# A change to a kernel

A Trainium2 kernel in raw Bass. Each change is traced through the code before it is run; then its result is given, and at the end why.

## The inputs

From the reference program:

~~~python
kernel_name = 'mk_early_fusion_embed_d4_tok_img1024_r4_ca3ba5'
~~~

The reference program's inputs, by name, type and shape:

~~~text
x: float32 [16, 3, 96, 96]
x_txt: int32 [16, 32]
L0_tok_W: float32 [256, 768]
L0_tok_b: float32 [256]
L0_tok_cls_token: float32 [1, 1, 256]
L0_tok_pos_embedding: float32 [1, 37, 256]
L0_txt_emb: float32 [8000, 256]
L0_txt_pos_emb: float32 [1024, 256]
L0_txt_A_diag: float32 [4, 64]
L0_txt_B: float32 [4, 256, 64]
L0_txt_C: float32 [4, 64, 256]
L0_txt_D: float32 [4, 256, 256]
L0_txt_w1: float32 [4, 256, 1024]
L0_txt_b1: float32 [4, 1024]
L0_txt_w2: float32 [4, 1024, 256]
L0_txt_b2: float32 [4, 256]
L0_txt_ln1_s: float32 [4, 256]
L0_txt_ln1_b: float32 [4, 256]
L0_txt_ln2_s: float32 [4, 256]
L0_txt_ln2_b: float32 [4, 256]
L0_txt_lnf_s: float32 [256]
L0_txt_lnf_b: float32 [256]
L0_attn_norm_w: float32 [256]
L0_attn_norm_b: float32 [256]
L0_attn_in_proj_w: float32 [1024, 256]
L0_attn_conv_w: float32 [512, 1, 4]
L0_attn_conv_b: float32 [512]
L0_attn_x_proj_w: float32 [33, 512]
L0_attn_dt_w: float32 [512, 1]
L0_attn_dt_b: float32 [512]
L0_attn_A_log: float32 [512, 16]
L0_attn_D_skip: float32 [512]
L0_attn_out_proj_w: float32 [256, 512]
L0_ffn_router_w0: float32 [256, 32]
L0_ffn_wg0: float32 [32, 256, 128]
L0_ffn_wu0: float32 [32, 256, 128]
L0_ffn_wd0: float32 [32, 128, 256]
L0_ffn_router_w1: float32 [256, 32]
L0_ffn_wg1: float32 [32, 256, 128]
L0_ffn_wu1: float32 [32, 256, 128]
L0_ffn_wd1: float32 [32, 128, 256]
L1_attn_c_attn_w: float32 [256, 768]
L1_attn_c_attn_b: float32 [768]
L1_attn_c_proj_w: float32 [256, 256]
L1_attn_c_proj_b: float32 [256]
L1_ffn_fast_b: float32 [16, 16]
L1_ffn_w_fc: float32 [1024, 256]
L1_ffn_w_proj: float32 [256, 1024]
L1_ffn_u: float32 [1024, 16]
L1_ffn_v: float32 [16, 256]
L1_ffn_gate: float32 []
L2_attn_Wq_w: float32 [256, 256]
L2_attn_Wq_b: float32 [256]
L2_attn_Wk_w: float32 [256, 256]
L2_attn_Wk_b: float32 [256]
L2_attn_Wv_w: float32 [256, 256]
L2_attn_Wv_b: float32 [256]
L2_attn_Wo_w: float32 [256, 256]
L2_attn_Wo_b: float32 [256]
L2_ffn_ln_gamma: float32 [256]
L2_ffn_ln_beta: float32 [256]
L2_ffn_fc1_q: int32 [256, 1024]
L2_ffn_fc1_scales: float32 [2, 1024]
L2_ffn_fc1_bias: float32 [1024]
L2_ffn_fc2_q: int32 [1024, 256]
L2_ffn_fc2_scales: float32 [8, 256]
L2_ffn_fc2_bias: float32 [256]
L3_attn_Wq: float32 [256, 256]
L3_attn_bq: float32 [256]
L3_attn_Wk: float32 [256, 256]
L3_attn_bk: float32 [256]
L3_attn_Wv: float32 [256, 256]
L3_attn_bv: float32 [256]
L3_attn_Wo: float32 [256, 256]
L3_attn_bo: float32 [256]
L3_ffn_router_w: float32 [8, 256]
L3_ffn_w1: float32 [256, 2048]
L3_ffn_w2: float32 [2048, 256]
~~~

## The kernel

This version passes the check below. Parts that the changes do not touch are left out, as marked.

~~~python
from contextlib import ExitStack, contextmanager
import numpy as np
import concourse.bass as bass
from concourse import mybir
ALU = mybir.AluOpType
ACT = mybir.ActivationFunctionType
F32 = mybir.dt.float32
BF16 = mybir.dt.bfloat16
I32 = mybir.dt.int32
AX_X = mybir.AxisListType.X
P = 128
D = 256
KD = D // P
BATCH = 16
PATCHES = 36
TEXT = 32
SEQ = 1 + PATCHES + TEXT
N = BATCH * SEQ
NCH = 3
CW = N // NCH
CHUNKS = [(c * CW, CW) for c in range(NCH)]
BANK = 512
# ... lines 23 to 34 left out
NQT = 2 + NHARD
# ... lines 36 to 39 left out
TAKEN = -3e38
GATHER_SEM = 109
SEM0 = 110
# ... lines 43 to 49 stand in the diff
    ("dt_w", 4), ("dt_b", 4), ("D_skip", 4), ("conv_w", 16), ("A_log", 64), ("c_attn_b", 6), ("c_proj_b", 2),
    ("gate", 1), ("Wq_b", 2), ("Wk_b", 2), ("Wv_b", 2), ("Wo_b", 2), ("gamma", 2), ("beta", 2), ("fc1_b", 8),
    ("fc2_b", 2), ("bq", 2), ("bk", 2), ("bv", 2), ("bo", 2),
# ... lines 53 to 58 left out
def stage(nc, *names):
    with ExitStack() as held:
        sems = [held.enter_context(nc.semaphore(name=n, num=SEM0 + i)) for i, n in enumerate(names)]
        with nc.Block() as block:
            yield (block, *sems)
        nc.all_engine_barrier(sems_to_clear=range(SEM0, SEM0 + len(names)))
def linker(eng, sem, start=0):
    count = [0]
    def link(ins):
        count[0] += 1
        ins.then_inc(sem, 1)
        eng.wait_ge(sem, start + count[0])
    return link
class Mem:
    def __init__(self, nc, dram):
# ... lines 74 to 76 left out
        self.xn = sb("xn", [P, KD, N])
# ... lines 78 to 80 left out
        self.big1 = sb("big1", [P, 8, N])
        self.big2 = sb("big2", [P, 8, N])
# ... lines 83 to 86 left out
        self.ident = sb("ident", [P, P])
        self.small = sb("small", [P, 2048])
        self.parts = sb("parts", [P, 2, N], BF16)
        self.pick = sb("pick", [P, 32 * P], BF16)
        self.ident_bf = sb("ident_bf", [P, P], BF16)
        self.order = sb("order", [ROWT, E0])
        self.ps = nc.alloc_psum_tensor("ps", [P, 8 * BANK], F32)
# ... lines 94 to 97 left out
    def bank(self, b, n=BANK, rows=P):
        return self.ps[0:rows, b * BANK:b * BANK + n]
# ... lines 100 to 149 left out
def linear(nc, m, src, w, n_in, n_out, chunks, drain, on="scalar", rows=P):
    with stage(nc, "product_ready", "product_taken", "drain_step") as (block, product_ready, product_taken, drain_step):
# ... lines 152 to 163 left out
        def take(eng):
            link = linker(eng, drain_step)
            g = 0
            for j in range(n_out):
                for o, n in chunks:
                    eng.wait_ge(product_ready, g + 1)
                    drain(j, o, n, m.bank(g % 8, n, rows), link).then_inc(product_taken, 1)
# ... lines 171 to 179 left out
def load(nc, *pairs):
    with stage(nc, "landed_sp", "landed_act") as (block, landed_sp, landed_act):
        @block.sync
        def _(sp):
            for dst, src in pairs[0::2]:
                sp.dma_start(dst, src).then_inc(landed_sp, 16)
            sp.wait_ge(landed_sp, 16 * len(pairs[0::2]))
        @block.scalar
        def _(act):
            for dst, src in pairs[1::2]:
                act.dma_start(dst, src).then_inc(landed_act, 16)
            if pairs[1::2]:
                act.wait_ge(landed_act, 16 * len(pairs[1::2]))
# ... lines 193 to 198 stand in the diff
        @block.sync
        def _(sp):
            sp.dma_start(m.vec[:, :], d["vec"]).then_inc(landed, 16)
# ... lines 202 to 208 stand in the diff
            nc.vector.tensor_copy(m.pick[:, :], pick)
            nc.vector.tensor_copy(m.ident_bf[:, :], m.ident[:, :])
        @block.gpsimd
        def _(pool):
            nc.gpsimd.memset(m.eps[:, :], EPS)
            nc.gpsimd.memset(m.mean_w[:, :], 1.0 / D)
def patch_tokens(nc, m, d):
    kin = 6
    w = m.wa[:, 0:kin * D].rearrange("p (k n) -> p k n", k=kin)
# ... lines 218 to 222 left out
    half = BATCH // 2
    with stage(nc, "product_ready", "pos_ready", "step") as (block, product_ready, pos_ready, step):
        @block.tensor
        def _(pe):
            for j in range(KD):
                for c in range(2):
                    for k in range(kin):
                        ins = nc.tensor.matmul(m.bank(2 * j + c, half * PATCHES), w[:, k, j * P:j * P + P],
                                               patches[:, k, c * half * PATCHES:(c + 1) * half * PATCHES],
                                               start=k == 0, stop=k == kin - 1)
                    ins.then_inc(product_ready, 1)
        @block.vector
        def _(dve):
            for k in range(KD):
                nc.vector.tensor_scalar(pos[:, k, 1:37], pos[:, k, 1:37], m.v("tok_b", k), None,
                                        ALU.add).then_inc(pos_ready, 1)
                nc.vector.tensor_scalar(pos[:, k, 0:1], pos[:, k, 0:1], m.v("cls", k), None,
                                        ALU.add).then_inc(pos_ready, 1)
# ... lines 241 to 250 left out
def text_encoder(nc, m, d):
    nt = BATCH * TEXT
    flat1 = m.big1[:, :, :].rearrange("p a b -> p (a b)")
    x = flat1[:, 0:KD * nt].rearrange("p (k n) -> p k n", k=KD)
    xn = flat1[:, KD * nt:2 * KD * nt].rearrange("p (k n) -> p k n", k=KD)
    cen = flat1[:, 2 * KD * nt:3 * KD * nt].rearrange("p (k n) -> p k n", k=KD)
    sq = flat1[:, 3 * KD * nt:4 * KD * nt].rearrange("p (k n) -> p k n", k=KD)
    rows = flat1[:, 4 * KD * nt:6 * KD * nt].rearrange("p (j n) -> p j n", j=8)[:, 0:4, :]
    hid = m.big2[:, :, :].rearrange("p a b -> p (a b)")[:, 0:8 * nt].rearrange("p (k n) -> p k n", k=8)
    work = (cen, sq, m.small)
    idx = nc.alloc_sbuf_tensor("idx", [P, 4], I32)
# ... lines 262 to 265 left out
    gathered = nc.alloc_semaphore("gathered", num=GATHER_SEM)
# ... lines 267 to 281 left out
        def _(pool):
            pool.wait_ge(index_step, 3)
            for j in range(4):
                pool.indirect_dma_start(
                    rows[:, j, :], None, d["emb"], bass.IndirectOffsetOnAxis(ap=idx[:, j:j + 1], axis=0),
                ).then_inc(gathered, 16)
        @block.tensor
        def _(pe):
            pe.wait_ge(gathered, 64)
            for k in range(KD):
                for j in range(4):
                    ins = nc.tensor.transpose(m.bank(k)[:, j * P:j * P + P], rows[:, j, k * P:k * P + P],
                                              m.ident[:, :])
                ins.then_inc(turned, 1)
# ... lines 296 to 306 left out
    with nc.Fori(0, LAYERS) as layer:
# ... lines 308 to 310 left out
        with stage(nc, "input_ready", "decay_step", "scanned", "mixed") as (
                block, input_ready, decay_step, scanned, mixed):
            @block.scalar
            def _(act):
                nc.scalar.activation(a, m.lvec[0:STATE, L["A"]:L["A"] + 1], ACT.Sigmoid).then_inc(decay_step, 1)
# ... lines 316 to 330 left out
            def _(dve):
                dve.wait_ge(decay_step, 1)
                nc.vector.tensor_scalar(decay, fresh, a, None, ALU.mult).then_inc(decay_step, 1)
                dve.wait_ge(decay_step, 2)
                dve.wait_ge(input_ready, 1)
                nc.vector.tensor_tensor_scan(states, decay, m.bank(0, nt, STATE), 0.0, ALU.mult,
                                             ALU.add).then_inc(scanned, 1)
# ... lines 338 to 348 left out
def pieces(base, n):
    at = base
    while at < base + n:
        k = min(base + n, (at // BANK + 1) * BANK) - at
        yield at, at - base, k
        at += k
def selective_scan(nc, m, d):
    x2 = m.big2[:, 0:KD, :]
    xi, z = m.big1[:, 0:4, :], m.big1[:, 4:8, :]
    xc, delta = m.big2[:, 0:4, :], m.big2[:, 4:8, :]
    w_in = m.wa[:, 0:2048].rearrange("p (k n) -> p k n", k=KD)
    w_dt = m.wa[:, 2048:2560].rearrange("p (k n) -> p k n", k=4)
    w_bc = m.wa[:, 2560:3072].rearrange("p (k n) -> p k n", k=4)
    w_out = m.wa[:, 3072:4096].rearrange("p (k n) -> p k n", k=4)
    neg_a = m.small[:, 1200:1264]
# ... lines 364 to 368 left out
    with stage(nc, "conv_step", "conv_ready", "rates_ready") as (block, conv_step, conv_ready, rates_ready):
        @block.vector
        def _(dve):
            link = linker(dve, conv_step)
            for k in range(4):
                link(nc.vector.tensor_scalar(xc[:, k, :], xi[:, k, :], m.v("conv_w", 4 * k + 3), m.v("conv_b", k),
                                             ALU.mult, ALU.add))
                to = xc[:, k, :].rearrange("p (b t) -> p b t", t=SEQ)
# ... lines 377 to 386 left out
        def _(act):
            c = VEC["A_log"][0]
            nc.scalar.activation(neg_a, m.vec[:, c:c + 64], ACT.Exp).then_inc(rates_ready, 1)
            for k in range(4):
                act.wait_ge(conv_ready, k + 1)
                nc.scalar.activation(xc[:, k, :], xc[:, k, :], ACT.Silu)
            for k in range(4):
                nc.scalar.activation(z[:, k, :], z[:, k, :], ACT.Silu)
# ... lines 395 to 397 left out
        def _(pe):
            for c, (o, n) in enumerate(CHUNKS):
                for k in range(4):
                    ins = nc.tensor.matmul(m.bank(c, n), w_dt[:, k, :], xc[:, k, o:o + n], start=k == 0, stop=k == 3)
                ins.then_inc(dt_ready, 1)
# ... lines 403 to 419 left out
        def _(dve):
            for k in range(4):
                dve.wait_ge(log_ready, k + 1)
                nc.vector.scalar_tensor_tensor(out=delta[:, k, :], in0=delta[:, k, :], scalar=0.0,
                                               in1=m.s1[:, k % 2, :], op0=ALU.max, op1=ALU.add).then_inc(dt_taken, 1)
            dve.wait_ge(dt_taken, 4)
            for k in range(4):
                nc.vector.tensor_tensor(xi[:, k, :], delta[:, k, :], xc[:, k, :], ALU.mult)
# ... lines 428 to 444 left out
    for k in range(4):
        u = xi[:, k, :]
        with stage(nc, "cleared", "skip_ready", "b_ready", "c_ready", "c_taken", "summed", "decay_ready",
# ... lines 448 to 520 left out
            def _(dve):
# ... lines 522 to 525 left out
                def step(i, s, peeled=False):
# ... lines 527 to 534 left out
                    nc.vector.tensor_tensor_scan(state[s], decay[s], inflow, 0.0, ALU.mult,
                                                 ALU.add).then_inc(scanned, 1)
# ... lines 537 to 548 left out
def route(nc, m, groups, experts, w, sigmoid):
    g_all = NROWT * groups
    ne = groups * experts
# ... lines 552 to 554 left out
    sc, key, one, two, tmp = (tile3(i) for i in range(5))
    order = m.order[0:ROWT, E0 - experts:E0].unsqueeze(1).broadcast_to([ROWT, g_all, experts])
    red = [m.small[0:ROWT, 32 * i:32 * i + g_all].unsqueeze(2) for i in range(4)]
    wide = lambda a: a.broadcast_to([ROWT, g_all, experts])
    parts = m.big2[:, :, :].rearrange("p a b -> p (a b)")[0:ROWT, 0:g_all * 64].bitcast(BF16).rearrange(
        "p (g s) -> p g s", s=P)
    half = NROWT // 2
    with stage(nc, "logits_ready", "logits_taken", "exp_ready", "route_step", "parts_ready", "turned",
# ... lines 563 to 565 left out
        def _(pe):
            for t in range(NROWT):
                at = (t // half) * BANK + (t % half) * ne
                for k in range(KD):
# ... lines 570 to 575 stand in the diff
                    at = (2 + 2 * g) * 2 * BANK + (t // 11) * 2 * BANK + (t % 11) * ROWT
                    ins = nc.tensor.transpose(m.ps_bf[:, at:at + ROWT], parts[:, t * groups + g, :],
                                              m.ident_bf[0:ROWT, 0:ROWT])
                ins.then_inc(turned, 1)
        @block.scalar
# ... lines 581 to 586 stand in the diff
                nc.scalar.copy(m.parts[:, g, 0:11 * ROWT], m.ps_bf[:, base:base + 11 * ROWT])
                nc.scalar.copy(m.parts[:, g, 11 * ROWT:N], m.ps_bf[:, base + 2 * BANK:base + 2 * BANK + ROWT])
        @block.vector
# ... lines 590 to 596 stand in the diff
                                           m.ps[0:ROWT, b * BANK:b * BANK + cols_ // 2].rearrange(
                                               "p (g e) -> p g e", e=experts)))
            if sigmoid:
# ... lines 600 to 603 left out
            else:
                link(nc.vector.tensor_reduce(red[0].squeeze(2), sc, AX_X, ALU.max))
                tt(sc, sc, wide(red[0]), ALU.subtract).then_inc(logits_taken, 1)
# ... lines 607 to 610 left out
            def first_of_max(of, best, out):
                link(nc.vector.tensor_reduce(best.squeeze(2), of, AX_X, ALU.max))
                link(tt(key, of, wide(best), ALU.is_equal))
                link(tt(key, key, order, ALU.mult))
                link(nc.vector.tensor_reduce(red[3].squeeze(2), key, AX_X, ALU.max))
                link(tt(out, order, wide(red[3]), ALU.is_equal))
# ... lines 617 to 737 stand in the diff
        def _(pe):
            for b in range(BATCH):
                if b >= 4:
                    pe.wait_ge(rows_taken, b - 3)
                for k in range(KD):
                    ins = nc.tensor.matmul(m.bank(b % 4, D, SEQ), m.xn[:, k, b * SEQ:(b + 1) * SEQ], w_v(k),
                                           start=k == 0, stop=k == KD - 1)
                ins.then_inc(rows_ready, 1)
        @block.scalar
        def _(act):
            for b in range(BATCH):
                act.wait_ge(rows_ready, b + 1)
                nc.scalar.copy(v[:, b, :], m.bank(b % 4, D, SEQ)).then_inc(rows_taken, 1)
def attend(nc, m, mask_dram, v_bias, topk):
    q, k = m.big1[:, 0:2, :], m.big1[:, 2:4, :]
    flat1 = m.big1[:, :, :].rearrange("p a b -> p (a b)")
    v = flat1[0:SEQ, 4 * N:4 * N + BATCH * D].rearrange("p (b n) -> p b n", b=BATCH)
    flat2 = m.big2[:, :, :].rearrange("p a b -> p (a b)")
    used = [0]
# ... lines 757 to 772 left out
    wide = lambda a: a.unsqueeze(2).broadcast_to([P, NQT, SEQ])
    load(nc, (mask, mask_dram), (head_of, m.dram["head_of"]))
    steps, ROUND = 2 * BATCH, 4
    def value(i, r, more=0):
        return i * ROUND + (r + more)
    def wait(eng, sem, i, r, more):
        n = value(i, r, more)
        if not (isinstance(n, int) and n <= 0):
            eng.wait_ge(sem, n)
    def batch(i, r):
        return bass.ds((i * 2 + r // 2) * SEQ, SEQ)
    def rounds(eng, step):
# ... lines 785 to 794 left out
    def shifted_by(i, r, more):
        return i + (r + more) // ROUND, (r + more) % ROUND
# ... lines 797 to 824 left out
            def step(i, r):
                if has(i, r, 2):
                    set_out_queries(*shifted_by(i, r, 2))
                if has(i, r, 0):
                    set_out_values(i, r)
# ... lines 830 to 858 left out
            def step(i, r):
                if has(i, r, 2):
                    scores(*shifted_by(i, r, 2))
                if has(i, r, 0):
                    turn(i, r)
                if has(i, r, -1):
                    output(*shifted_by(i, r, -1))
# ... lines 866 to 888 left out
            def step(i, r):
                if has(i, r, 1):
                    exp(*shifted_by(i, r, 1))
                if has(i, r, 0):
                    take_turned(i, r)
                if has(i, r, -1):
                    take_output(*shifted_by(i, r, -1))
# ... lines 896 to 934 left out
            def step(i, r):
                if has(i, r, 0):
                    divide(i, r)
                if has(i, r, 2):
                    shift(*shifted_by(i, r, 2))
# ... lines 940 to 977 left out
def attention2(nc, m, d):
# ... lines 979 to 982 left out
    flat1 = m.big1[:, :, :].rearrange("p a b -> p (a b)")
# ... lines 984 to 986 left out
    flat2 = m.big2[:, :, :].rearrange("p a b -> p (a b)")
    G = 4
# ... lines 989 to 992 left out
    red = [flat2[0:SEQ, 2500 + 8 * g:2500 + 8 * g + G] for g in range(BATCH // G)]
    att = m.s3
    load(nc, (mask, d["mask2"]))
    with stage(nc, "scores_ready", "abs_ready", "step", "shifted", "exp_ready", "weights_ready", "turned",
               "turned_taken", "out_ready", "out_taken") as (
            block, scores_ready, abs_ready, step, shifted, exp_ready, weights_ready, turned, turned_taken, out_ready, out_taken):
        wide = lambda a: a.unsqueeze(2).broadcast_to([SEQ, G, SEQ])
# ... lines 1000 to 1028 left out
        def _(act):
# ... lines 1030 to 1035 left out
            for g in tiles:
                act.wait_ge(turned, g + 1)
                nc.scalar.copy(turned_sb[g], m.bank(4 + g % 2, W, SEQ)).then_inc(turned_taken, 1)
# ... lines 1039 to 1043 left out
        def _(dve):
            link = linker(dve, step)
            for g in tiles:
# ... lines 1047 to 1050 left out
                nc.vector.tensor_tensor(s, s, wide(red[g]), ALU.subtract).then_inc(shifted, 1)
            for g in tiles:
                dve.wait_ge(exp_ready, g + 1)
                s = score[g].rearrange("p (i n) -> p i n", i=G)
                link(nc.vector.tensor_reduce(red[g], s, AX_X, ALU.add))
# ... lines 1056 to 1062 stand in the diff
    inv = scale[:, tiles:2 * tiles]
    sc = scale[:, 0:tiles]
    with stage(nc, "step") as (block, step):
# ... lines 1066 to 1080 left out
def ternary_mlp(nc, m, d):
    flat1 = m.big1[:, :, :].rearrange("p a b -> p (a b)")
# ... lines 1083 to 1094 left out
    with stage(nc, "mid_ready", "mid_taken", "turned", "turned_taken") as (
            block, mid_ready, mid_taken, turned, turned_taken):
        @block.tensor
        def _(pe):
# ... lines 1099 to 1102 left out
            for k in range(KD):
                for c in range(2):
                    b = 2 + 2 * k + c
                    for i in range(4):
                        j = 4 * c + i
                        to = m.ps[:, b * BANK + i * P:b * BANK + (i + 1) * P]
# ... lines 1109 to 1112 left out
            for g in range(4):
                b = 2 + g
                pe.wait_ge(turned_taken, g + 1)
                for i in range(2):
                    for j in range(2):
                        k = 2 * g + i
                        to = m.ps[:, b * BANK + (2 * i + j) * P:b * BANK + (2 * i + j + 1) * P]
# ... lines 1120 to 1142 left out
    flat1 = m.big1[:, :, :].rearrange("p a b -> p (a b)")
# ... lines 1144 to 1150 left out
        def _(dve):
            for w, q, s in ((w1, raw[0], raw[2]), (w2, raw[1], raw[3])):
                nc.vector.scalar_tensor_tensor(out=w, in0=q.bitcast(I32), scalar=-128.0, in1=s, op0=ALU.add,
                                               op1=ALU.mult)
# ... lines 1155 to 1172 left out
    flat1 = m.big1[:, :, :].rearrange("p a b -> p (a b)")
    nf = 16
    units = [(c, f) for c in range(NCH) for f in range(nf)]
    squared = [flat1[:, i * CW:(i + 1) * CW] for i in range(2)]
    hidden = [flat1[:, (2 + i) * CW:(3 + i) * CW] for i in range(2)]
# ... lines 1178 to 1206 left out
        def _(act):
            for u in range(len(units)):
                act.wait_ge(up_ready, u + 1)
                if u >= 2:
                    act.wait_ge(hidden_ready, u - 1)
                nc.scalar.activation(squared[u % 2], m.bank(u % 2, CW), ACT.Relu).then_inc(relu_ready, 1)
                act.wait_ge(relu_ready, u + 1)
                nc.scalar.activation(squared[u % 2], squared[u % 2], ACT.Square).then_inc(square_ready, 1)
# ... lines 1215 to 1233 left out
def lay_out(i):
# ... lines 1235 to 1282 left out
    pick = np.zeros((P, 32, P), np.float32)
    for part in range(3):
        for e in range(32):
            pick[32 * part + e, e, :] = 1
    d["pick"] = pick.reshape(P, -1)
# ... lines 1288 to 1295 stand in the diff
    d["c_proj"] = rows_to_partitions(t("L1_attn_c_proj_w"))
    for name in ("Wq", "Wk", "Wv", "Wo"):
        d["L2" + name] = rows_to_partitions(t("L2_attn_%s_w" % name).T)
        d["L3" + name] = rows_to_partitions(t("L3_attn_%s" % name).T)
    query = np.concatenate([np.tile(np.arange(EASY), HPC), np.tile(np.arange(EASY, SEQ), HPC),
# ... lines 1301 to 1323 left out
def store(nc, m, out):
    with stage(nc, "stored") as (block, stored):
        @block.sync
        def _(sp):
            sp.dma_start(out, m.h[:, :, :].rearrange("p k n -> p (k n)")).then_inc(stored, 16)
            sp.wait_ge(stored, 16)
STAGES = ["patch_tokens", "text_encoder", "selective_scan", "mixture0", "attention1", "ternary_mlp", "attention2",
          "dequantised_mlp", "attention3", "mixture3"]
def build(nc, d, out):
    m = Mem(nc, d)
    setup(nc, m, d)
    patch_tokens(nc, m, d)
    text_encoder(nc, m, d)
    selective_scan(nc, m, d)
    mixture0(nc, m, d)
    attention1(nc, m, d)
    ternary_mlp(nc, m, d)
    attention2(nc, m, d)
    dequantised_mlp(nc, m, d)
# ... lines 1343 to 1345 left out
def kernel(**inputs):
# ... lines 1347 to 1355 left out
    got = np.asarray(r.results[0]["out"]).reshape(P, KD, BATCH, SEQ)
    return np.ascontiguousarray(got.transpose(2, 3, 1, 0)).reshape(BATCH, SEQ, D)
~~~

## The check

Each version is built for the chip and then run in the instruction-level simulator with its race detector on. The run must end, and the outputs must be finite and agree with the reference within bounds. A version can fail by a data race, a semaphore race, a deadlock, NaN or inf, wrong values, a read of memory that it has not written, or a refusal by the build. The simulator fills memory that was never written with NaN and refuses most reads of bytes that still belong to an earlier tile. The race detector takes semaphore waits and drains, with what follows from them, as order. Queue order serves between TensorE's matmuls and transposes, except in the row-tile case below; on another engine it does not order a compute instruction's write after an earlier compute instruction's read, whatever the distance. It also counts as data races, when nothing orders them, two engines on one PSUM bank and 32-partition quadrant, reads included; two matmuls from different row tiles of one tiling mode into one bank and quadrant; and two Pool instructions in which different Q7 cores both read or both write the same 16 partitions, the cores being counted from each operand's start partition. A wait on an engine's compute instruction covers its earlier compute instructions. Most reads of SBUF or PSUM bytes last written under another tensor's name are refused, padding included.

## Change 1, to the kernel above

~~~diff
--- before.py
+++ after.py
@@ -43,7 +43,13 @@
 TOPK = 32
 ROWT = 92
 NROWT = N // ROWT
+MAX_BLOCKS = 98
+MAX_ROUNDS = 25
+TABLE = 4 * (MAX_ROUNDS + 1)
 E0, E3 = 32, 8
+ROUTE_AT = {"tri": (0, ROWT, ROWT), "ones": (96, P, P), "iota": (224, P, ROWT), "token": (352, NROWT, ROWT),
+            "place": (364, 1, P)}
+ROUTE_CONSTS = 365
 VEC = {}
 for _name, _n in (
     ("tok_b", 2), ("cls", 2), ("lnf_s", 2), ("lnf_b", 2), ("norm_w", 2), ("norm_b", 2), ("conv_b", 4),
@@ -193,6 +199,15 @@
 def full(t):
     return lambda k, o, n: t[:, k, o:o + n]
 def setup(nc, m, d):
+    rc = nc.alloc_sbuf_tensor("route_consts", [P, ROUTE_CONSTS], F32)
+    m.route_consts = {name: rc[0:rows, c:c + n] for name, (c, n, rows) in ROUTE_AT.items()}
+    m.pair_idx = nc.alloc_sbuf_tensor("pair_idx", [ROWT, 4 * NROWT], I32)[:, :]
+    m.slot_token = nc.alloc_sbuf_tensor("slot_token", [P, TABLE], I32)[:, :]
+    m.block_expert = nc.alloc_sbuf_tensor("block_expert", [1, TABLE], I32)[:, :]
+    m.rounds = nc.alloc_sbuf_tensor("rounds", [1, 1], I32)[:, :]
+    m.block_idx = [nc.alloc_sbuf_tensor("block_idx%d" % i, [P, 1], I32)[:, :] for i in range(4)]
+    m.gathered = [nc.alloc_semaphore("gathered%d" % i, num=GATHER_SEM + 60 + i) for i in range(4)]
+    m.fetched = [nc.alloc_semaphore("fetched%d" % i, num=GATHER_SEM + 70 + i) for i in range(16)]
     m.eps = nc.alloc_sbuf_tensor("eps", [P, 1], F32)
     pick = m.big1[:, :, :].rearrange("p a b -> p (a b)")[:, 0:32 * P]
     with stage(nc, "landed") as (block, landed):
@@ -202,7 +217,8 @@
             sp.dma_start(m.ident[:, :], d["ident"]).then_inc(landed, 16)
             sp.dma_start(pick, d["pick"]).then_inc(landed, 16)
             sp.dma_start(m.order[:, :], d["order"]).then_inc(landed, 16)
-            sp.wait_ge(landed, 64)
+            sp.dma_start(rc[:, :], d["route_consts"]).then_inc(landed, 16)
+            sp.wait_ge(landed, 80)
         @block.vector
         def _(dve):
             dve.wait_ge(landed, 64)
@@ -570,6 +586,8 @@
                     ins = nc.tensor.matmul(m.ps[0:ROWT, at:at + ne], m.xn[:, k, t * ROWT:(t + 1) * ROWT],
                                            w[:, k, :], start=k == 0, stop=k == KD - 1)
             ins.then_inc(logits_ready, 1)
+            if not sigmoid:
+                return
             pe.wait_ge(parts_ready, 1)
             for g in range(groups):
                 for t in range(NROWT):
@@ -581,6 +599,8 @@
         def _(act):
             act.wait_ge(logits_taken, 1)
             nc.scalar.activation(sc, sc, ACT.Exp, scale=-1.0 if sigmoid else 1.0).then_inc(exp_ready, 1)
+            if not sigmoid:
+                return
             for g in range(groups):
                 act.wait_ge(turned, g + 1)
                 base = (2 + 2 * g) * 2 * BANK
@@ -590,7 +610,8 @@
         def _(dve):
             link = linker(dve, route_step)
             tt, ts = nc.vector.tensor_tensor, nc.vector.tensor_scalar
-            link(nc.vector.memset(parts, 0.0))
+            if sigmoid:
+                link(nc.vector.memset(parts, 0.0))
             dve.wait_ge(logits_ready, 1)
             for b in range(2):
                 link(nc.vector.tensor_copy(sc[:, b * (g_all // 2):(b + 1) * (g_all // 2), :],
@@ -617,121 +638,327 @@
             first_of_max(sc, red[0], one)
             link(nc.vector.scalar_tensor_tensor(out=tmp, in0=one, scalar=-4.0, in1=sc, op0=ALU.mult, op1=ALU.add))
             first_of_max(tmp, red[1], two)
+            if not sigmoid:
+                for r in red[0:2]:
+                    ts(r, r, 0.5, None, ALU.mult)
+                return
             link(tt(one, one, wide(red[0]), ALU.mult))
             link(tt(two, two, wide(red[1]), ALU.mult))
             link(tt(one, one, two, ALU.add))
-            if sigmoid:
-                link(tt(red[0], red[0], red[1], ALU.add))
-                link(ts(red[0], red[0], 1e-20, None, ALU.add))
-                link(nc.vector.reciprocal(red[0], red[0]))
-                link(tt(one, one, wide(red[0]), ALU.mult))
-            else:
-                link(ts(one, one, 0.5, None, ALU.mult))
+            link(tt(red[0], red[0], red[1], ALU.add))
+            link(ts(red[0], red[0], 1e-20, None, ALU.add))
+            link(nc.vector.reciprocal(red[0], red[0]))
+            link(tt(one, one, wide(red[0]), ALU.mult))
             for p in range(3):
                 part = parts[:, :, 32 * p:32 * p + experts]
                 link(nc.vector.tensor_copy(part, one))
                 if p < 2:
                     link(tt(one, one, part, ALU.subtract))
             nc.vector.engine_nop().then_inc(parts_ready, 1)
+FLOOR = 0.498046875
+MAGIC = 1.5 * 2.0 ** 23
 def mixture0(nc, m, d):
     wr = m.small[:, 1200:1200 + KD * 2 * E0].rearrange("p (k n) -> p k n", k=KD)
     load(nc, (wr, d["router"]))
     layernorm(nc, m, full(m.h), full(m.xn), CHUNKS)
     route(nc, m, 2, E0, wr, False)
-    per, groups = 4, 2
-    span = per * 768
-    units = [(g, c, e) for g in range(groups) for c in range(NCH) for e in range(per)]
-    nu = len(units)
-    w = [m.big1[:, :, :].rearrange("p a b -> p (a b)")[:, g * span:(g + 1) * span].rearrange(
-        "p (e n) -> p e n", e=per) for g in range(groups)]
+    blocks = dispatch(nc, m, d)
+    run_blocks(nc, m, d, blocks)
+    combine(nc, m, blocks)
+def dispatch(nc, m, d):
+    ne = 2 * E0
+    g_all = 2 * NROWT
+    wide_n = g_all * E0
+    flat1 = m.big1[:, :, :].rearrange("p a b -> p (a b)")
     flat2 = m.big2[:, :, :].rearrange("p a b -> p (a b)")
-    gated = [flat2[:, i * CW:(i + 1) * CW] for i in range(2)]
-    hidden = [flat2[:, (2 + i) * CW:(3 + i) * CW] for i in range(2)]
-    iters = E0 // per
-    with stage(nc, "weights_0", "weights_1", "gate_ready", "up_ready", "silu_ready", "hidden_step", "down_ready",
-               "sum_taken", "group_done") as (
-            block, weights_0, weights_1, gate_ready, up_ready, silu_ready, hidden_step, down_ready, sum_taken,
-            group_done):
-        weights = (weights_0, weights_1)
+    tile = lambda i, rows=ROWT: flat1[0:rows, i * 768:(i + 1) * 768]
+    one, two, both, slot, tmp = tile(2), tile(3), tile(1), tile(0), tile(4)
+    by_expert = lambda a: a.rearrange("p (t e) -> p t e", e=ne)
+    by_group = lambda a: a.rearrange("p (g e) -> p g e", e=E0)
+    before = flat1[:, 3840:3840 + wide_n]
+    c = m.route_consts
+    tri, ones, iota, token, place = c["tri"], c["ones"], c["iota"], c["token"], c["place"]
+    counts, n_blocks, ends, starts, hits = (flat1[:, 4700 + 64 * i:4764 + 64 * i] for i in range(5))
+    pair_slot, pair_block, pair_place = (flat1[0:ROWT, 5100 + 48 * i:5148 + 48 * i] for i in range(3))
+    expert_col = flat1[:, 5300:5301]
+    rounds_f = flat1[0:1, 5302:5303]
+    place_hot = [flat1[0:ROWT, 5400 + P * i:5400 + P * (i + 1)] for i in range(4)]
+    block_hot = [flat1[0:ROWT, 6000 + TABLE * i:6000 + TABLE * (i + 1)] for i in range(4)]
+    rows = flat2[0:ROWT, 0:NROWT * D].rearrange("p (t n) -> p t n", n=D)
+    x_rows = nc.dram_tensor("x_rows", (N, D), F32).ap()
+    y_rows = nc.dram_tensor("y_rows", (TABLE * P, D), F32).ap()
+    pair_idx = m.pair_idx
+    slot_token, block_expert, rounds = m.slot_token, m.block_expert, m.rounds
+    half = wide_n // 2
+    pairs = 2 * g_all
+    with stage(nc, "both_ready", "sums_ready", "step", "pairs_ready", "hot_ready", "hot_used", "table_ready",
+               "experts_ready", "experts_turned", "rows_turned", "rows_taken", "rows_stored") as (
+            block, both_ready, sums_ready, step, pairs_ready, hot_ready, hot_used, table_ready, experts_ready,
+            experts_turned, rows_turned, rows_taken, rows_stored):
+        @block.tensor
+        def _(pe):
+            pe.wait_ge(both_ready, 1)
+            for b in range(2):
+                nc.tensor.matmul(m.bank(b, half, ROWT), tri[0:ROWT, 0:ROWT], both[:, b * half:(b + 1) * half],
+                                 start=True, stop=True)
+                ins = nc.tensor.matmul(m.bank(2 + b, half), ones[0:ROWT, :], both[:, b * half:(b + 1) * half],
+                                       start=True, stop=True)
+            ins.then_inc(sums_ready, 1)
+            for t in range(NROWT):
+                if t >= 2:
+                    pe.wait_ge(rows_taken, t - 1)
+                for k in range(KD):
+                    ins = nc.tensor.transpose(m.ps[0:ROWT, (4 + t % 2) * BANK + k * P:(4 + t % 2) * BANK + (k + 1) * P],
+                                              m.xn[:, k, t * ROWT:(t + 1) * ROWT], m.ident[:, :])
+                ins.then_inc(rows_turned, 1)
+            pe.wait_ge(experts_ready, 1)
+            nc.tensor.transpose(m.ps[0:1, 7 * BANK:7 * BANK + TABLE], expert_col[0:TABLE, :],
+                                m.ident[0:TABLE, 0:TABLE]).then_inc(experts_turned, 1)
+            for a in range(pairs):
+                pe.wait_ge(hot_ready, 2 * (a + 1))
+                nc.tensor.matmul(m.ps[:, 6 * BANK:6 * BANK + TABLE], place_hot[a % 4], block_hot[a % 4],
+                                 start=a == 0, stop=a == pairs - 1).then_inc(hot_used, 1)
+        @block.scalar
+        def _(act):
+            for t in range(NROWT):
+                act.wait_ge(rows_turned, t + 1)
+                nc.scalar.copy(rows[:, t, :], m.bank(4 + t % 2, D, ROWT)).then_inc(rows_taken, 1)
         @block.sync
         def _(sp):
-            for g in range(groups):
-                sp.dma_start(w[g].rearrange("p e n -> p (e n)"), d["experts"][0, g]).then_inc(weights[g], 16)
-            with sp.Fori(1, iters) as i:
-                for g in range(groups):
-                    sp.wait_ge(group_done, groups * (i - 1) + g + 1)
-                    sp.dma_start(w[g].rearrange("p e n -> p (e n)"), d["experts"][i, g]).then_inc(weights[g], 16)
+            sp.wait_ge(rows_taken, NROWT)
+            sp.dma_start(x_rows.rearrange("(t p) n -> p t n", p=ROWT), rows).then_inc(rows_stored, 16)
+            sp.wait_ge(rows_stored, 16)
+        @block.vector
+        def _(dve):
+            link = linker(dve, step)
+            tt, ts = nc.vector.tensor_tensor, nc.vector.tensor_scalar
+            tt(both, one, two, ALU.add).then_inc(both_ready, 1)
+            link(nc.vector.memset(before[:, 0:ne], 0.0))
+            dve.wait_ge(sums_ready, 1)
+            per_bank = NROWT // 2
+            for t in range(NROWT):
+                total = m.ps[:, (2 + t // per_bank) * BANK + (t % per_bank) * ne:][:, 0:ne]
+                out = counts if t == NROWT - 1 else before[:, (t + 1) * ne:(t + 2) * ne]
+                link(tt(out, before[:, t * ne:(t + 1) * ne], total, ALU.add))
+            link(ts(n_blocks, counts, 1.0 / P, (P - 1.0) / P - FLOOR, ALU.mult, ALU.add))
+            link(ts(n_blocks, n_blocks, MAGIC, -MAGIC, ALU.add, ALU.add))
+            link(nc.vector.tensor_tensor_scan(ends, ones[:, 0:ne], n_blocks, 0.0, ALU.mult, ALU.add))
+            link(tt(starts, ends, n_blocks, ALU.subtract))
+            link(ts(hits, ends, place, None, ALU.is_le))
+            link(nc.vector.tensor_reduce(expert_col, hits, AX_X, ALU.add))
+            ts(expert_col, expert_col, ne - 1.0, None, ALU.min).then_inc(experts_ready, 1)
+            link(ts(rounds_f, ends[0:1, ne - 1:ne], 0.25, 0.75 - 0.375, ALU.mult, ALU.add))
+            link(ts(rounds_f, rounds_f, MAGIC, -MAGIC, ALU.add, ALU.add))
+            link(nc.vector.tensor_copy(rounds, rounds_f))
+            link(ts(starts, starts, float(P), None, ALU.mult))
+            for b in range(2):
+                link(tt(slot[:, b * half:(b + 1) * half], before[0:ROWT, b * half:(b + 1) * half],
+                        m.bank(b, half, ROWT), ALU.add))
+            link(tt(by_expert(slot), by_expert(slot),
+                    starts[0:ROWT, :].unsqueeze(1).broadcast_to([ROWT, NROWT, ne]), ALU.add))
+            for i, pick in enumerate((one, two)):
+                link(tt(tmp, pick, slot, ALU.mult))
+                link(nc.vector.tensor_reduce(pair_slot[:, i * g_all:(i + 1) * g_all], by_group(tmp), AX_X, ALU.add))
+            link(nc.vector.tensor_copy(pair_idx, pair_slot))
+            link(ts(pair_block, pair_slot, 1.0 / P, -FLOOR, ALU.mult, ALU.add))
+            link(ts(pair_block, pair_block, MAGIC, -MAGIC, ALU.add, ALU.add))
+            link(nc.vector.scalar_tensor_tensor(out=pair_place, in0=pair_block, scalar=-float(P), in1=pair_slot,
+                                                op0=ALU.mult, op1=ALU.add))
+            dve.wait_ge(experts_turned, 1)
+            link(nc.vector.tensor_copy(block_expert, m.ps[0:1, 7 * BANK:7 * BANK + TABLE]))
+            for a in range(pairs):
+                if a >= 4:
+                    dve.wait_ge(hot_used, a - 3)
+                t = (a % g_all) // 2
+                ts(place_hot[a % 4], iota[:, 0:P], pair_place[:, a:a + 1], None, ALU.is_equal).then_inc(hot_ready, 1)
+                ts(block_hot[a % 4], iota[:, 0:TABLE], pair_block[:, a:a + 1], token[:, t:t + 1], ALU.is_equal,
+                   ALU.mult).then_inc(hot_ready, 1)
+            dve.wait_ge(hot_used, pairs)
+            nc.vector.tensor_copy(slot_token, m.ps[:, 6 * BANK:6 * BANK + TABLE])
+    return x_rows, y_rows, pair_idx, slot_token, block_expert, rounds
+def run_blocks(nc, m, d, blocks):
+    x_rows, y_rows, _, slot_token, block_expert, rounds = blocks
+    ROUND = 4
+    flat1 = m.big1[:, :, :].rearrange("p a b -> p (a b)")
+    flat2 = m.big2[:, :, :].rearrange("p a b -> p (a b)")
+    w = [flat1[:, i * 768:(i + 1) * 768] for i in range(ROUND)]
+    xr = [flat1[:, 3072 + i * D:3072 + (i + 1) * D] for i in range(ROUND)]
+    xt = [flat1[:, 4096 + i * D:4096 + (i + 1) * D] for i in range(ROUND)]
+    gated = [flat2[:, i * P:(i + 1) * P] for i in range(ROUND)]
+    hidden = [flat2[:, 512 + i * P:512 + (i + 1) * P] for i in range(ROUND)]
+    y = [flat2[:, 1024 + i * D:1024 + (i + 1) * D] for i in range(ROUND)]
+    idx = m.block_idx
+    gathered = m.gathered
+    experts = d["experts"]
+    def value(i, r, more=0):
+        return i * ROUND + (r + more)
+    def wait(eng, sem, i, r, more):
+        n = value(i, r, more)
+        if not (isinstance(n, int) and n <= 0):
+            eng.wait_ge(sem, n)
+    def shifted_by(i, r, more):
+        return i + (r + more) // ROUND, (r + more) % ROUND
+    def all_rounds(eng, step, lead):
+        for t in range(-lead, ROUND):
+            step(t // ROUND, t % ROUND)
+        n = eng.value_load(rounds, min_val=2, max_val=MAX_ROUNDS)
+        with eng.Fori(1, n) as i:
+            for r in range(ROUND):
+                step(i, r)
+        return n
+    with stage(nc, "weights_0", "weights_1", "weights_2", "weights_3", "stored_0", "stored_1", "stored_2", "stored_3",
+               "index_ready", "rows_turned", "xt_ready", "gate_ready", "silu_ready", "hidden_ready", "down_ready",
+               "y_ready") as (
+            block, weights_0, weights_1, weights_2, weights_3, stored_0, stored_1, stored_2, stored_3, index_ready,
+            rows_turned, xt_ready, gate_ready, silu_ready, hidden_ready, down_ready, y_ready):
+        weights = (weights_0, weights_1, weights_2, weights_3)
+        stored = (stored_0, stored_1, stored_2, stored_3)
+        @block.sync
+        def _(sp):
+            def load_expert(i, r):
+                wait(sp, down_ready, i, r, 1 - ROUND)
+                e = sp.value_load(block_expert[0:1, bass.ds(value(i, r), 1)], min_val=0, max_val=2 * E0 - 1)
+                sp.dma_start(w[r], experts[bass.ds(e, 1)].squeeze(0)).then_inc(weights[r], 16)
+            def step(i, r):
+                n = value(i, r)
+                if not isinstance(n, int) or n >= 0:
+                    wait(sp, y_ready, i, r, 1)
+                    sp.dma_start(y_rows[bass.ds(n * P, P), :], y[r]).then_inc(stored[r], 16)
+                load_expert(*shifted_by(i, r, ROUND))
+            n = all_rounds(sp, step, ROUND)
+            for r in range(ROUND):
+                sp.wait_ge(stored[r], n * 16)
+                sp.wait_ge(weights[r], n * 16 + 16)
+        @block.gpsimd
+        def _(pool):
+            def gather(i, r):
+                wait(pool, rows_turned, i, r, 1 - ROUND)
+                nc.gpsimd.tensor_copy(idx[r], slot_token[:, bass.ds(value(i, r), 1)]).then_inc(index_ready, 1)
+                wait(pool, index_ready, i, r, 1)
+                pool.indirect_dma_start(xr[r], None, x_rows, bass.IndirectOffsetOnAxis(ap=idx[r], axis=0)).then_inc(
+                    gathered[r], 16)
+            def step(i, r):
+                gather(*shifted_by(i, r, ROUND))
+            n = all_rounds(pool, step, ROUND)
+            for r in range(ROUND):
+                pool.wait_ge(gathered[r], n * 16 + 16)
         @block.tensor
         def _(pe):
-            def first(i, u):
-                g, c, e = units[u]
-                o = c * CW
-                if c == 0 and e == 0:
-                    pe.wait_ge(weights[g], 16 * (i + 1))
-                if u >= 2:
-                    pe.wait_ge(hidden_step, 2 * (nu * i + u - 1))
-                b = u % 2
+            def turn(i, r):
+                pe.wait_ge(gathered[r], i * 16 + 16)
+                wait(pe, xt_ready, i, r, -1)
                 for k in range(KD):
-                    ins = nc.tensor.matmul(m.bank(b, CW), w[g][:, e, k * P:k * P + P], m.xn[:, k, o:o + CW],
-                                           start=k == 0, stop=k == KD - 1)
+                    to = (r % 2) * BANK + k * P
+                    ins = nc.tensor.transpose(m.ps[:, to:to + P], xr[r][:, k * P:(k + 1) * P], m.ident[:, :])
+                ins.then_inc(rows_turned, 1)
+            def gate_up(i, r):
+                pe.wait_ge(weights[r], i * 16 + 16)
+                wait(pe, xt_ready, i, r, 1)
+                wait(pe, hidden_ready, i, r, -1)
+                for half in range(2):
+                    to = (2 + r % 2) * BANK + half * P
+                    for k in range(KD):
+                        ins = nc.tensor.matmul(m.ps[:, to:to + P], w[r][:, half * D + k * P:half * D + (k + 1) * P],
+                                               xt[r][:, k * P:(k + 1) * P], start=k == 0, stop=k == KD - 1)
                 ins.then_inc(gate_ready, 1)
-                for k in range(KD):
-                    nc.tensor.matmul(m.bank(2 + b, CW), w[g][:, e, 256 + k * P:256 + k * P + P],
-                                     m.xn[:, k, o:o + CW], start=k == 0, stop=k == KD - 1)
-                nc.tensor.matmul(m.bank(4 + b, CW), m.pick[:, bass.ds((i * per + e) * P, P)],
-                                 m.parts[:, g, o:o + CW], start=True, stop=True).then_inc(up_ready, 1)
-            def down(i, u):
-                g, c, e = units[u]
-                pe.wait_ge(hidden_step, 2 * (nu * i + u + 1))
-                if e == 0 and not (isinstance(i, int) and u == 0):
-                    pe.wait_ge(sum_taken, KD * (nu // per) * i + KD * (u // per))
-                for j in range(KD):
-                    ins = nc.tensor.matmul(m.bank(6 + j, CW), w[g][:, e, 512 + j * P:512 + j * P + P],
-                                           hidden[u % 2], start=e == 0, stop=e == per - 1)
-                if e == per - 1:
-                    ins.then_inc(down_ready, 1)
-                    if c == NCH - 1:
-                        pe.wait_ge(down_ready, nu // per * i + u // per + 1)
-                        pe.sem_inc(group_done, 1)
-            def experts_of(i):
-                first(i, 0)
-                for u in range(nu):
-                    if u + 1 < nu:
-                        first(i, u + 1)
-                    down(i, u)
-            experts_of(0)
-            with pe.Fori(1, iters) as i:
-                experts_of(i)
+            def down(i, r):
+                wait(pe, hidden_ready, i, r, 1)
+                wait(pe, y_ready, i, r, -1)
+                nc.tensor.matmul(m.bank(4 + r % 2, D), hidden[r], w[r][:, 2 * D:3 * D], start=True,
+                                 stop=True).then_inc(down_ready, 1)
+            def step(i, r):
+                turn(*shifted_by(i, r, 2))
+                n = value(i, r, 1)
+                if not isinstance(n, int) or n >= 0:
+                    gate_up(*shifted_by(i, r, 1))
+                n = value(i, r)
+                if not isinstance(n, int) or n >= 0:
+                    down(i, r)
+            all_rounds(pe, step, 2)
         @block.scalar
         def _(act):
-            with act.Fori(0, iters) as i:
-                for u in range(nu):
-                    act.wait_ge(gate_ready, nu * i + u + 1)
-                    if u >= 2:
-                        act.wait_ge(hidden_step, 2 * (nu * i + u - 1))
-                    nc.scalar.activation(gated[u % 2], m.bank(u % 2, CW), ACT.Silu).then_inc(silu_ready, 1)
+            def step(i, r):
+                n = value(i, r, 1)
+                if not isinstance(n, int) or n >= 0:
+                    i1, r1 = shifted_by(i, r, 1)
+                    wait(act, gate_ready, i1, r1, 1)
+                    wait(act, hidden_ready, i1, r1, 1 - ROUND)
+                    nc.scalar.activation(gated[r1], m.ps[:, (2 + r1 % 2) * BANK:(2 + r1 % 2) * BANK + P],
+                                         ACT.Silu).then_inc(silu_ready, 1)
+                n = value(i, r)
+                if not isinstance(n, int) or n >= 0:
+                    wait(act, down_ready, i, r, 1)
+                    if not isinstance(i, int) or i >= 1:
+                        act.wait_ge(stored[r], i * 16)
+                    nc.scalar.copy(y[r], m.bank(4 + r % 2, D)).then_inc(y_ready, 1)
+            all_rounds(act, step, 1)
         @block.vector
         def _(dve):
-            def take_sum(i, s):
-                g, c, _ = units[s * per]
-                dve.wait_ge(down_ready, nu // per * i + s + 1)
-                for j in range(KD):
-                    out = m.h[:, j, c * CW:(c + 1) * CW]
-                    nc.vector.tensor_tensor(out, out, m.bank(6 + j, CW), ALU.add).then_inc(sum_taken, 1)
-            with dve.Fori(0, iters) as i:
-                for u in range(nu):
-                    g, c, e = units[u]
-                    dve.wait_ge(silu_ready, nu * i + u + 1)
-                    dve.wait_ge(up_ready, nu * i + u + 1)
-                    nc.vector.tensor_tensor(gated[u % 2], gated[u % 2], m.bank(2 + u % 2, CW),
-                                            ALU.mult).then_inc(hidden_step, 1)
-                    dve.wait_ge(hidden_step, 2 * (nu * i + u) + 1)
-                    nc.vector.tensor_tensor(hidden[u % 2], gated[u % 2], m.bank(4 + u % 2, CW),
-                                            ALU.mult).then_inc(hidden_step, 1)
-                    if e == 0 and u:
-                        take_sum(i, u // per - 1)
-                take_sum(i, nu // per - 1)
-                dve.wait_ge(sum_taken, KD * (nu // per) * (i + 1))
+            def step(i, r):
+                i2, r2 = shifted_by(i, r, 2)
+                wait(dve, rows_turned, i2, r2, 1)
+                wait(dve, gate_ready, i2, r2, 1 - ROUND)
+                nc.vector.tensor_copy(xt[r2], m.bank(r2 % 2, D)).then_inc(xt_ready, 1)
+                n = value(i, r, 1)
+                if not isinstance(n, int) or n >= 0:
+                    i1, r1 = shifted_by(i, r, 1)
+                    wait(dve, silu_ready, i1, r1, 1)
+                    wait(dve, down_ready, i1, r1, 1 - ROUND)
+                    at = (2 + r1 % 2) * BANK + P
+                    nc.vector.tensor_tensor(hidden[r1], gated[r1], m.ps[:, at:at + P], ALU.mult).then_inc(
+                        hidden_ready, 1)
+            all_rounds(dve, step, 2)
+def combine(nc, m, blocks):
+    _, y_rows, pair_idx, _, _, _ = blocks
+    g_all = 2 * NROWT
+    flat2 = m.big2[:, :, :].rearrange("p a b -> p (a b)")
+    ring = 16
+    got = [flat2[0:ROWT, i * D:(i + 1) * D] for i in range(ring)]
+    diag = [flat2[0:ROWT, ring * D + i * P:ring * D + i * P + ROWT] for i in range(8)]
+    weight = [m.small[0:ROWT, 32 * i:32 * i + g_all] for i in range(2)]
+    order = [(t, choice * g_all + 2 * t + g) for t in range(NROWT) for choice in range(2) for g in range(2)]
+    with stage(nc, "diag_ready", "used", "sum_taken") as (block, diag_ready, used, sum_taken):
+        @block.gpsimd
+        def _(pool):
+            for n, (_, a) in enumerate(order):
+                if n >= ring:
+                    pool.wait_ge(used, n - ring + 1)
+                pool.indirect_dma_start(got[n % ring], None, y_rows, bass.IndirectOffsetOnAxis(
+                    ap=pair_idx[:, a:a + 1], axis=0)).then_inc(m.fetched[n % ring], 16)
+        @block.vector
+        def _(dve):
+            def diagonal(n):
+                a = order[n][1]
+                if n >= 8:
+                    dve.wait_ge(used, n - 7)
+                nc.vector.tensor_scalar(diag[n % 8], m.ident[0:ROWT, 0:ROWT],
+                                        weight[a // g_all][:, a % g_all:a % g_all + 1], None,
+                                        ALU.mult).then_inc(diag_ready, 1)
+            for n in range(4):
+                diagonal(n)
+            for t in range(NROWT):
+                if t + 1 < NROWT:
+                    for n in range(4 * t + 4, 4 * t + 8):
+                        diagonal(n)
+                dve.wait_ge(used, 4 * (t + 1))
+                out = m.h[:, :, t * ROWT:(t + 1) * ROWT]
+                nc.vector.tensor_tensor(out, out, m.ps[:, (t % 2) * BANK:(t % 2) * BANK + KD * ROWT].rearrange(
+                    "p (k n) -> p k n", k=KD), ALU.add).then_inc(sum_taken, 1)
+        @block.tensor
+        def _(pe):
+            for t in range(NROWT):
+                if t >= 2:
+                    pe.wait_ge(sum_taken, t - 1)
+                for q in range(4):
+                    n = 4 * t + q
+                    pe.wait_ge(m.fetched[n % ring], 16 * (n // ring + 1))
+                    pe.wait_ge(diag_ready, n + 1)
+                    for k in range(KD):
+                        to = (t % 2) * BANK + k * ROWT
+                        ins = nc.tensor.matmul(m.ps[:, to:to + ROWT], got[n % ring][:, k * P:(k + 1) * P],
+                                               diag[n % 8], start=q == 0 and k == 0, stop=q == 3,
+                                               skip_group_check=True)
+                    ins.then_inc(used, 1)
 def value_rows(nc, m, w_v, v):
     with stage(nc, "rows_ready", "rows_taken") as (block, rows_ready, rows_taken):
         @block.tensor
@@ -1056,7 +1283,6 @@
                 link(nc.vector.reciprocal(red[g], red[g]))
                 nc.vector.tensor_tensor(s, s, wide(red[g]), ALU.mult).then_inc(weights_ready, 1)
     project(nc, m, w_o, lambda j: m.v("Wo_b", j))
-MAGIC = 1.5 * 2.0 ** 23
 def ternary(nc, m, w, tmp, scale, width):
     tiles = w.shape[1]
     wide = lambda a: a.unsqueeze(2).broadcast_to([P, tiles, width])
@@ -1288,8 +1514,14 @@
     d["router"] = rows_to_partitions(np.concatenate([t("L0_ffn_router_w0"), t("L0_ffn_router_w1")], axis=1))
     experts = [np.concatenate([rows_to_partitions(t("L0_ffn_wg%d" % g)), rows_to_partitions(t("L0_ffn_wu%d" % g)),
                                t("L0_ffn_wd%d" % g)], axis=2) for g in range(2)]
-    d["experts"] = np.ascontiguousarray(
-        np.stack(experts).reshape(2, 8, 4, P, 768).transpose(1, 0, 3, 2, 4).reshape(8, 2, P, 4 * 768))
+    d["experts"] = np.concatenate(experts, axis=0)
+    rc = np.zeros((P, ROUTE_CONSTS), f)
+    rc[:ROWT, 0:ROWT] = np.triu(np.ones((ROWT, ROWT), f), 1)
+    rc[:, 96:224] = 1
+    rc[:, 224:352] = np.arange(P)
+    rc[:, 352:364] = np.arange(NROWT)[None, :] * ROWT + np.arange(P)[:, None]
+    rc[:, 364] = np.arange(P)
+    d["route_consts"] = rc
     order = np.tile(np.arange(E0, 0, -1, dtype=f), (ROWT, 1))
     d["order"] = order
     d["c_attn"] = rows_to_partitions(t("L1_attn_c_attn_w"))
~~~

### Trace

1. Hunks in order.
   - Constants: MAX_BLOCKS, MAX_ROUNDS, TABLE = 104, ROUTE_AT, ROUTE_CONSTS = 365.
   - `setup`: new SBUF tensors (`route_consts`, `pair_idx`, `slot_token`, `block_expert`, `rounds`, four `block_idx`), semaphores 169-172 and 179-194.
   - `setup` stage: a fifth DMA on `landed`; SP's wait becomes 80.
   - `route`: early returns for `not sigmoid` on PE, ACT, DVE; scaling of `red[0:2]` by 0.5.
   - `mixture0`: replaced by `dispatch` (banks 0-7, big1, big2), `run_blocks` (banks 0-5, 17 stage semaphores) and `combine` (banks 0-1).
   - MAGIC moves up; host `experts` becomes [64, P, 768]; `route_consts` is filled.

2. The `setup` stage. SP issues five DMAs on one semaphore: `vec`, `ident`, `pick`, `order`, `rc`, each `.then_inc(landed, 16)`. Total 80, and `sp.wait_ge(landed, 80)` fits. The DVE line is context and still reads `dve.wait_ge(landed, 64)`. Next come `tensor_copy(m.pick[:, :], pick)` and `tensor_copy(m.ident_bf[:, :], m.ident[:, :])`. In the version before, four DMAs made 64 the full total. Question: does 64 of 80 still imply that `pick` and `ident` landed? Four whole DMAs out of five reach 64, for example `vec`, `ident`, `order` and `rc` with `pick` outstanding. Partial engine counts of all five can reach it too. One queue might be thought to rescue this. The Trainium skill's DMA page states that completion is not FIFO per issuing engine, and that two DMAs in flight sharing a semaphore can meet a wait meant for the earlier one. Nothing else in the stage orders DVE after the `pick` DMA: SP's wait for 80 is on SP, and the stage barrier comes after the copies. So this wait can be met by different increments, and the copy of `pick` may overlap its load. Finding; the rest is checked for anything met earlier.

3. `route` with `sigmoid` False. PE returns after `logits_ready`, ACT after `exp_ready`, DVE after the scaling. The removed waits (`parts_ready`, `turned`) go with their removed producers. `red[0]` and `red[1]` were written by linked reduces, so the scaling reads finished data. They lie in `m.small` columns 0-23 and 32-55, which `combine` reads as `weight`; nothing between writes them.

4. `dispatch` sizes: N = 1104, NROWT = 12, g_all = 24, wide_n = 768, half = 384. Regions of big1: tiles 0-3839, `before` 3840-4607, five 64-wide tables 4700-5019, pair tables 5100-5243, `place_hot` 5400-5911, `block_hot` 6000-6415, inside 8832. Banks: prefix in 0,1, totals in 2,3, row transposes in 4,5, table in 6, expert row in 7. DVE reads 0-3 after `sums_ready`; ACT alone reads 4,5, and PE returns to bank 4 at t=2 only after `rows_taken` 1. No two engines share a bank unordered.

5. `dispatch` arithmetic. Block count is round(count/128 + 0.494140625): 0 gives 0, 1 gives 0.502 and so 1, 128 gives 1.494 and so 1, 129 gives 2. Rounds are round(blocks/4 + 0.375): 4 gives 1, 5 gives 2. Pairs number 4416, so blocks are at most 98 and rounds at most 25; at least 35 blocks exist, so `min_val=2` holds. `tri` is strictly upper, so the matmul with it as lhsT gives the exclusive prefix over partitions. Slot 127 rounds 0.494 to block 0 and slot 128 rounds 0.502 to block 1.

6. The hot loop, 48 pairs. DVE at a=4 waits `hot_used` 1, at a=47 waits 44; PE waits `hot_ready` 2(a+1), last 96. Slot a%4 is thus free before rewriting. The bank 6 group starts once at a=0 and stops at a=47, and DVE waits for 48 before reading. `expert_col` reaches PE through `experts_ready`. PE waits there only after its 12 transposes, which depend on ACT alone, so no cycle.

7. `run_blocks` first trips. SP at t=-4..-1 loads experts for blocks 0-3 with no wait; at (0,0) it waits `y_ready` 1, stores, then loads block 4 after `down_ready` 1. Pool gathers block 4 after `rows_turned` 1, waiting `index_ready` 5 before the DMA. PE at t=-2 turns block 0; at t=-1 turns 1 and does `gate_up(0,0)` after `xt_ready` 1; at t=0 turns 2 after `xt_ready` 1, does gate_up 1 after `xt_ready` 2, then down 0 after `hidden_ready` 1. DVE produces xt 0, then xt 1 and hidden 0, then xt 2 and hidden 1. ACT produces silu 0, then silu 1 and y 0. Every wait names work already issued by its producer.

8. Middle trip, i=5, r=0, block 20. Down waits `y_ready` 19, so bank 4's block 18 was copied out. ACT's y waits `stored[0]` 80, which is five stores, blocks 0 to 16. `gate_up` runs block 21 into bank 3 after `hidden_ready` 20, so DVE finished block 19 there; ACT's read of the same bank precedes DVE's through `silu_ready`. `weights[1]` needs 96, and its next load waits `down_ready` 22, so only one load per semaphore is in flight.

9. Last trip, n=25. SP loads up to table index 103, the last of 104. Pool gathers blocks 100-103 and waits n*16+16 on each semaphore; PE turns 100 and 101 and runs gate_up 100, with hidden 100 and silu 100 matching. All DMA counts are waited before the stage clears. Unused table slots hold token 0 and expert 63, both legal indices, and `x_rows` was stored with `rows_stored` 16 waited.

10. `combine`. Semaphore `fetched[n%16]` is reused only after `used` n-15, which follows PE's wait for the previous fetch. `diag[n%8]` at n=8 waits `used` 1. For each t only q=0, k=0 has start: it clears bank t%2's bits, k=1 then overwrites its clear columns and later q add, the PSUM page's rule for two groups in one bank. At t=2 PE waits `sum_taken` 1; DVE reads after `used` 4(t+1). Gathered rows of `y_rows` all belong to stored blocks.

11. Host layout: expert g*32+e matches the router's concatenated columns; gate, up and down sit at 0, 256 and 512 of 768. Allocations outside the hunks are left out, so no SBUF total can be formed; growth is under 3 KiB per partition.

12. Weighing: the routing code closes on its own waits. The one fault is in `setup`, the first stage run: `dve.wait_ge(landed, 64)` against five increments of 16. It holds on every schedule as an ambiguous wait; the unordered read of `pick` is its consequence, so a data-race report is the nearest alternative. Forecast: a semaphore race at `landed`.

Verdict before the run: it fails with a semaphore race (chance of passing: 8 in 100).

### Result

The version failed with a semaphore race.

~~~text
SemaphoreRace: DVE (I-61) waits for semaphore $110 landed >= 64, which can be met by SP (I-52) (incremented it to 16), SP (I-53) (incremented it to 32), SP (I-54) (incremented it to 48), SP (I-55) (incremented it to 64) and also by SP (I-53) (incremented it to 32), SP (I-54) (incremented it to 48), SP (I-55) (incremented it to 64), SP (I-56) (incremented it to 80): on hardware the wait may pass after either.
~~~

## Trying a fix

Trace step 2 found this fault: I-52 to I-56 are its five DMAs on `landed`, and I-61 is the DVE wait left at 64 while SP's became 80. The repair tried here makes DVE wait for all five; the other printed waits match their totals.

~~~diff
--- before.py
+++ after.py
@@ -222,5 +222,5 @@
         @block.vector
         def _(dve):
-            dve.wait_ge(landed, 64)
+            dve.wait_ge(landed, 80)
             nc.vector.tensor_copy(m.pick[:, :], pick)
             nc.vector.tensor_copy(m.ident_bf[:, :], m.ident[:, :])
~~~

Five increments of 16 make 80, so the DVE wait can be met only when every load has landed, `pick` and `ident` included. No count grows past 80 and no space is added. The stage still ends, since SP already waits for the same total. The remaining risk is a fault further on that the first one hid, in `dispatch`, `run_blocks` or `combine`; their printed waits and bank uses close on recount, so a pass is likely. Chance of passing: 83 in 100.

The patched version passed the check.

The pass confirms that one number in `setup` kept the version from passing, and that nothing behind it fails the check with the inputs given. The patched version was not run on a chip. The patch cures the fault and keeps the whole change. DVE's copies now also wait for `route_consts`, which they do not read, so they can no longer overlap that load. Giving that load a semaphore of its own, with SP waiting on both, would leave 64 the full count for DVE; this was not run.

## Why change 1 failed

The rule is the message's: a wait that different increments can meet is a race. An increment that the wait does not count is safe when it is ordered after the wait or after the increments that the wait counts; here SP issues all five loads with no wait between them, so the added one is ordered after neither. Before the change `setup` put four DMAs on `landed`, so 64 was the complete total, and that alone protected DVE's unchanged line.

A chip could be harmed too, though this was not run: the copies could read bytes of `pick` or `ident` that have not landed. The checker reported the ambiguous wait, not a data race.

The trace in hindsight. The forecast was right. Step 2 decided it, by setting five increments of 16 against the unchanged wait and refusing queue order as an excuse.

Two counts are false. Step 1 says "17 stage semaphores" for `run_blocks`; the names number 16 (four `weights`, four `stored`, eight others). Step 6 says "its 12 transposes"; 12 tiles by KD = 2 make 24. Neither touches the finding.

The failure settled only the wait in `setup`. The patched version's pass bears out what steps 3 to 10 conclude of `route`, `dispatch`, `run_blocks` and `combine`, as far as the check reaches, but proves no single argument in them. That `dispatch` finds `one` and `two` where `route` left them rests on left-out lines, and no step of the trace checks it; the outputs agreeing with the reference speak for it.

To carry over. When a DMA is added to a semaphore that several engines wait on, recount the total. Unless the new DMA's increment is ordered after a wait, or after the increments which that wait counts, raise that wait to the new total, whichever engine it is on, or give the new DMA a semaphore of its own. While transfers that share a semaphore are in flight together, a smaller multiple of 16 does not say which of them have landed.
